# A change to a kernel

A Trainium2 kernel in raw Bass. Each change is traced through the code before it is run; then its result is given, and at the end why.

## The inputs

From the reference program:

~~~python
kernel_name = 'mk_hybrid_d1_jaxref_r4_739cc8'
~~~

The reference program's inputs, by name, type and shape:

~~~text
L0_attn_a_x: float32 [8, 512, 256]
L0_attn_a_attn_W: float32 [256, 512]
L0_attn_a_attn_b: float32 [512]
L0_attn_a_freq_W: float32 [512, 64]
L0_attn_a_freq_b: float32 [64]
L0_attn_a_out_W: float32 [128, 256]
L0_attn_a_out_b: float32 [256]
L0_attn_a_proj_W: float32 [256, 256]
L0_attn_a_proj_b: float32 [256]
L0_attn_a_identity: float32 [256]
L0_attn_b_Wq: float32 [256, 256]
L0_attn_b_Wk: float32 [256, 256]
L0_attn_b_Wv: float32 [256, 256]
L0_attn_b_Wo: float32 [256, 256]
L0_attn_b_gamma: float32 [16]
L0_attn_b_beta: float32 [16]
L0_ffn_Wg: float32 [256, 1024]
L0_ffn_bg: float32 [1024]
L0_ffn_Wu: float32 [256, 1024]
L0_ffn_bu: float32 [1024]
L0_ffn_Wd: float32 [1024, 256]
L0_ffn_bd: float32 [256]
L0_ffn_Wq: float32 [256, 512]
L0_ffn_keys: float32 [4, 64, 2, 64]
L0_ffn_down_embed: float32 [1024, 256]
L0_ffn_up_embed: float32 [1024, 256]
~~~

## The kernel

This version passes the check below. Parts that the changes do not touch are left out, as marked.

~~~python
from contextlib import ExitStack
import math
import concourse.bass as bass
from concourse import mybir
F32 = mybir.dt.float32
F32R = mybir.dt.float32r
BF16 = mybir.dt.bfloat16
U16 = mybir.dt.uint16
I16 = mybir.dt.int16
I32 = mybir.dt.int32
ACT = mybir.ActivationFunctionType
ALU = mybir.AluOpType
AX = mybir.AxisListType
P = 128
B, T, C = 8, 512, 256
KC = C // P
TJ = T // P
# ... lines 18 to 22 left out
DCD, NEXP, H, NKEYS, KPH = 1024, 1024, 4, 64, 8
FC = DCD // P
# ... lines 25 to 38 left out
START = 1
# ... lines 40 to 82 left out
def setup(nc, w, io, sem):
    with ExitStack() as ctx:
# ... lines 85 to 181 left out
        with nc.Block() as block:
            @block.sync
            def _(sp):
# ... lines 185 to 192 left out
                for y in range(2):
                    for a in range(8):
                        sp.dma_start(w.ue[16 * a:16 * a + 16, y:FC:2, :], ue[y, a]).then_inc(w.ue_loaded, 16)
# ... lines 196 to 206 left out
            def _(pool):
# ... lines 208 to 213 left out
                pool.memset(w.first_ones[:, T:2 * T], 0.0).then_inc(bias_cleared, 1)
# ... lines 215 to 267 left out
            def _(dve):
# ... lines 269 to 282 left out
                dve.tensor_scalar(brow[0:1, f0 + NF:f0 + 2 * NF], fq_row[:], 1.0 / TURN, 0.25,
                                  ALU.mult, ALU.add).then_inc(chain, 1)
# ... lines 285 to 298 left out
def add_bias(pe, w, out, name, g, times=1):
    a, b = BIAS[name]
    rows = slice(32 * g, 32 * g + 32)
    parts = spread(w.bias3[rows, a:b], 1, times) if times > 1 else w.bias3[rows, a:b]
    return pe.matmul(out, w.ones3[rows, :], parts, start=True, stop=True)
def scan_attention(nc, w, sem):
    with ExitStack() as ctx:
# ... lines 306 to 316 left out
        whole, turns, wave = tmp("a_whole", [P, T]), tmp("a_turns", [P, T]), tmp("a_wave", [P, T])
        pause, idle = tmp("a_pause", [P, 1]), tmp("a_idle", [P, 1])
        peak, scale = tmp("a_peak", [P, TJ]), tmp("a_scale", [P, TJ, 2])
        S = w.scan_signals
# ... lines 321 to 328 left out
        with nc.Block() as block:
            @block.vector
            def _(dve):
                for b in range(B):
                    dve.wait_ge(w.x_loaded[b], 16)
                def moments(r):
                    for l in range(2):
                        for j in range(TJ):
                            dve.bn_stats(stats[l][:, j, :], w.x[:, bass.ds(r * 2 * TJ + l * TJ + j, 1), :]
                                         ).then_inc(S.stats_ready, 1)
                        dve.wait_ge(S.stats_ready, r * (2 * TJ) + (l + 1) * TJ + START)
                        dve.memset(pause[l][:], 0.0)
                        for j in range(TJ):
                            dve.bn_aggr(mv[l][:, j, :], stats[l][:, j, :]).then_inc(S.mv_ready, 1)
# ... lines 343 to 349 left out
                def a_round(i, last):
# ... lines 351 to 353 left out
                    for s in range(NS):
# ... lines 355 to 358 left out
                        for l in range(2):
# ... lines 360 to 365 left out
                            dve.tensor_scalar(peak[l][:], peak[l][:], 1e-6, None, ALU.add).then_inc(S.peak_eps, 1)
# ... lines 367 to 378 left out
                        if not last and s == 2:
                            moments(i + 1)
                        if not last and s == 4:
                            normalise(i + 1)
                    for l in range(2):
                        dve.wait_ge(S.proj_psum, nth(i, 1, 0, l) + START)
                        xs = w.x[:, bass.ds((i * 2 + l) * TJ, TJ), :].rearrange("p j c -> p (j c)")
                        dve.tensor_tensor(xs, zb[l][:], xs, ALU.add).then_inc(S.x_added, 1)
                moments(0)
# ... lines 388 to 392 left out
            def _(pool):
                with pool.Fori(0, ROUNDS) as i:
                    for l in range(2):
                        pool.wait_ge(S.mv_ready, i * (2 * TJ) + (l + 1) * TJ + START)
                        pool.wait_ge(S.xn_ready, i * (2 * TJ) + START)
                        pool.tensor_tensor(rstd[l][:], mv[l][:, :, 1], w.eps[:, 0:TJ], ALU.add).then_inc(S.var_eps, 1)
# ... lines 399 to 402 left out
            def _(pe):
                def turn_to(l, src, out):
                    for k in range(KC):
                        for j in range(TJ):
                            mm = pe.transpose(out[:, k * T + j * P:k * T + (j + 1) * P],
                                              src[:, j, k * P:(k + 1) * P], w.ident[:])
                    return mm
                def token_biases(l, bz, bg):
                    for n in range(2):
                        add_bias(pe, w, zb[l][:, n * T:(n + 1) * T], bz, n, 2)
                    if bg is not None:
                        add_bias(pe, w, gb[l][:], bg, 2, TJ)
                def tokens(l, lhsT, rz, rg, done):
                    for j in range(TJ):
                        for out, n, r in ((gb[l], P, rg), (zb[l], C, rz)):
                            for k, a in enumerate(lhsT if r is not None else []):
                                mm = pe.matmul(out[:, j * n:(j + 1) * n], a[:, j * P:(j + 1) * P], r[k],
                                               start=False, stop=k == len(lhsT) - 1, skip_group_check=True)
# ... lines 421 to 423 left out
                with pe.Fori(0, ROUNDS) as i:
                    for l in range(2):
                        pe.wait_ge(S.xn_ready, i * (2 * TJ) + (l + 1) * TJ + START)
                        pe.wait_ge(S.x_added, i * 2 + START)
# ... lines 428 to 433 left out
                    for s, n in enumerate(SHIFTS):
                        more = s < NS - 1
                        for l in range(2):
                            pe.matmul(fb[l][:], w.freq_bias[:], w.first_ones[:, T - n:2 * T - n], start=True, stop=True)
                            pe.wait_ge(S.gs_ready, nth(i, NS, s, l) + START)
                            for j in range(TJ):
                                width = min(P, T - j * P - n)
                                if width > 0:
                                    prev = gs[l][:, 2 * j].rearrange("p d n -> p (d n)")
                                    pe.matmul(fb[l][:, j * P + n:j * P + n + width], prev, w.ident[:, 0:width],
                                              start=False, stop=False, is_transpose=width == P, skip_group_check=True)
                            for j in range(TJ):
                                own = gs[l][:, 2 * j + 1].rearrange("p d n -> p (d n)")
                                mm = pe.matmul(fb[l][:, j * P:(j + 1) * P], own, w.ident[:],
                                               start=False, stop=True, is_transpose=True, skip_group_check=True)
                            mm.then_inc(S.f_psum, 1)
                            if l == 0 and s > 0:
                                for _ in range(3):
                                    pe.matmul(zb[l][:, 0:T], w.identb[:], spread(w.selb[:].rearrange("r h a l -> r (h a l)"), 1, 2),
# ... lines 453 to 489 left out
def experts_ffn(nc, w, io, sem, tag):
    with ExitStack() as ctx:
        def tmp(name, shape, dt=F32):
            return ctx.enter_context(nc.sbuf_tensor(f"{tag}_{name}", shape, dt))
        def psum(name, n):
# ... lines 495 to 500 stand in the diff
        xn = tmp("xn", [P, TJ, C])
        hot_x = xn[:].rearrange("p j c -> p (j c)").bitcast(BF16).rearrange("p (g r i) -> p g r i", g=G, i=KPH)
        wgu = [tmp("wg", [P, 2, KC, DCD], F32R), tmp("wu", [P, 2, KC, DCD], F32R)]
        E = tmp("E", [P, 2, H, T])
        mid = tmp("mid", [P, 4, T])
        gate = tmp("gate", [P, 2, T])
        reach = tmp("reach", [P, FC, T])
        hT = tmp("hT", [P, 2, KC, T], F32R)
        sim_row = tmp("sim", [P, TJ * 512])
        sim = sim_row[:].rearrange("p (t q h k) -> p t q h k", q=2, h=H, k=NKEYS)
        scoreT, digitsT = tmp("scoreT", [P, LQ, T]), tmp("digitsT", [P, LQ, T], BF16)
        digits = tmp("digits", [P, LQ, TJ, H, 2 * NHI], BF16)
# ... lines 513 to 518 stand in the diff
        scores = scoreT[:].rearrange("p q (t h r) -> p q t h r", h=H, r=2 * NHI)
        ranking = digitsT[:].rearrange("p q t -> p (q t)").bitcast(F32).rearrange("p (n g i) -> p n g i", g=G, i=KPH)
        top, below, expo = ranking[:, 0:2], ranking[:, 2:4], ranking[:, 4:6]
        idx = tmp("idx", [P, 2, G, KPH], U16)
        spare = E[:, 1].rearrange("p h t -> p (h t)")
# ... lines 524 to 528 left out
        total, ln_total, inv_total, offset, over, highest_sum = (tmp(n, [P, G]) for n in (
            "total", "ln_total", "inv_total", "offset", "over", "highest_sum"))
        idle, pause = tmp("idle", [P, 2]), tmp("pause", [P, 16])
        S = w.ffn_signals[tag]
        ROUNDS = B
        RANK_STEPS = 44
# ... lines 535 to 545 stand in the diff
        start = Turns(prepare, readers, [], [], S)
        def wide(turns, name):
            return two[turns.place(name)]
# ... lines 549 to 551 left out
        def lower_weights(engine, n):
            engine.wait_ge(upper_made, n + 1)
            upper, lower = (wgu[n][:, part].rearrange("p k n -> p (k n)") for part in range(2))
            engine.tensor_tensor(lower, whole_gu[n], upper.bitcast(F32), ALU.subtract).then_inc(weights_split, 1)
        weights_loaded = [sem(f"{tag}_wg_loaded"), sem(f"{tag}_wu_loaded")]
        upper_made, weights_split = sem(f"{tag}_upper_made"), sem(f"{tag}_weights_split")
        with nc.Block() as block:
# ... lines 559 to 564 left out
            def _(dve):
                dve.memset(over_cols[:], 0.0)
                def moments(r, tiles):
                    for j in tiles:
                        dve.bn_stats(stats[:, j, :], w.x[:, bass.ds(r * TJ + j, 1), :]).then_inc(S.stats_ready, 1)
                    dve.wait_ge(S.stats_ready, r * TJ + tiles[-1] + 1 + START)
                    dve.memset(pause[:, 15:16], 0.0)
                    for j in tiles:
                        dve.bn_aggr(mv[:, j, :], stats[:, j, :]).then_inc(S.mv_ready, 1)
                def rest_of_hT(i, turns):
                    dve.wait_ge(*turns.act_has_read(i, ("x", 0)))
                    dve.tensor_tensor(hT[:, 1].rearrange("p k t -> p (k t)"), wide(turns, ("x", 0))[:],
                                      hT[:, 0].rearrange("p k t -> p (k t)").bitcast(F32), ALU.subtract
                                      ).then_inc(S.dve_read, 1)
                def add_x(r):
                    dve.wait_ge(S.mix_used, r * FC + FC + START)
                    xs = w.x[:, bass.ds(r * TJ, TJ), :].rearrange("p j c -> p (j c)")
                    dve.tensor_tensor(xs, acc[:], xs, ALU.add).then_inc(S.x_added, 1)
                def a_round(i, turns, first, last):
# ... lines 584 to 587 left out
                    def link(name, ins):
                        steps[name] = len(steps) + 1
                        ins.then_inc(S.rank_step, 1)
                    def need(name):
                        dve.wait_ge(S.rank_step, i * RANK_STEPS + steps[name] + START)
                    def highest(t):
                        if t % 2 == 0:
                            dve.wait_ge(S.sim_first, i * 2 + t // 2 + 1 + START)
                        else:
                            dve.wait_ge(*steady.act_has_read(i - 1, ("m", t // 2)))
# ... lines 598 to 601 left out
                        link(("top", t), m)
                    def places(t):
# ... lines 604 to 608 left out
                        link(("idx", t), m)
                    def one_hot(t):
# ... lines 611 to 614 left out
                        link(("hot", t), dve.tensor_tensor(hot_y[t % 2], spread(w.iota_lo[:], 1, H),
                                                           spread(lo, 2, NKEYS), ALU.is_equal))
                    def half_code(t):
# ... lines 618 to 621 left out
                        link(("half", t), dve.scalar_tensor_tensor(
                            out=half_codes, in0=words[:, :, :, 2:4], scalar=2.0 ** 64, in1=words[:, :, :, 0:2],
                            op0=ALU.mult, op1=ALU.add))
                    def rank_code(t):
                        need(("half", t))
                        for h in range(H):
                            lo = half_codes[:, h].rearrange("p (q l) n -> p q l n", l=NHI)
                            m = dve.scalar_tensor_tensor(out=digits[:, :, t, h, NHI:], in0=lo[:, :, :, 1],
                                                         scalar=2.0 ** 32, in1=lo[:, :, :, 0], op0=ALU.mult, op1=ALU.add)
# ... lines 631 to 639 stand in the diff
                    places(0)
                    one_hot(0)
                    if not first:
                        add_x(i - 1)
                    for t in range(1, TJ):
                        highest(t)
                        half_code(t - 1)
# ... lines 647 to 654 stand in the diff
                    half_code(TJ - 1)
                    for rect, xs, ys in zip(rects(cand), (top[:, 0, :, 0:2], top[:, 0, :, 2:KPH]),
                                            (top[:, 1], top[:, 1, :, 0:2])):
                        n, m = xs.shape[-1], ys.shape[-1]
                        link(("cand", m), dve.tensor_tensor(rect, spread(xs, 3, m), spread(ys, 2, n), ALU.add))
                    rank_code(TJ - 1)
                    gated(2)
# ... lines 662 to 665 left out
                    link("best", m)
                    gated(3)
# ... lines 668 to 671 left out
                    link("marked", m)
                    link("hot_x", dve.tensor_tensor(hot_x, spread(w.iota_lo[:, 0:NHI, :], 1, G),
                                                    spread(idx[:, 0], 2, NHI), ALU.is_equal))
                    need("marked")
                    link("picked", dve.tensor_scalar(cand, marked, -3.0e38, 2048.0, ALU.is_equal, ALU.mult))
                    gated(4)
                    need("picked")
                    dve.wait_ge(S.expo_ready, i + 1 + START)
                    for rect, out, ys in zip(rects(cand), rects(weight), (expo[:, 1], expo[:, 1, :, 0:2])):
                        link(("weight", ys.shape[-1]), dve.tensor_tensor(out, rect, spread(ys, 2, rect.shape[2]), ALU.mult))
                    with nc.allow_low_precision(reason="whole multiples of 2048 up to 16384"):
                        for rect, rows in zip(rects(cand), (slice(0, 2), slice(2, KPH))):
                            link(("count", rows.start), dve.tensor_reduce(count_code[:, :, rows], rect, AX.X, ALU.add))
                    need(("weight", 2))
                    for rect, rows in zip(rects(weight), (slice(0, 2), slice(2, KPH))):
                        link(("sum", rows.start), dve.tensor_reduce(row_sum[:, :, rows], rect, AX.X, ALU.add))
                    need(("sum", 2))
                    link("rows", dve.tensor_tensor(row_sum, row_sum, expo[:, 0], ALU.mult))
                    need(("count", 2))
                    link("hot_count", dve.tensor_tensor(hot_x, hot_x, spread(count_code[:].bitcast(BF16), 2, NHI), ALU.mult))
                    need("rows")
                    dve.tensor_reduce(total[:], row_sum, AX.X, ALU.add).then_inc(S.total_ready, 1)
                    gated(5)
                    link("beyond", dve.scalar_tensor_tensor(out=beyond, in0=idx[:, 0], scalar=float(NHI), in1=row_sum,
                                                            op0=ALU.is_ge, op1=ALU.mult))
                    need("hot_count")
                    link("four", dve.tensor_tensor(hot_x[:, :, :, 0:4], hot_x[:, :, :, 0:4], hot_x[:, :, :, 4:8], ALU.add))
                    dve.wait_ge(S.total_ready, i + 1 + START)
                    link("inv", dve.reciprocal(inv_total[:], total[:]))
                    need("four")
                    link("two", dve.tensor_tensor(hot_x[:, :, :, 0:2], hot_x[:, :, :, 0:2], hot_x[:, :, :, 2:4], ALU.add))
                    link("over", dve.tensor_reduce(over[:], beyond, AX.X, ALU.add))
                    need("two")
                    of_all = digits[:].rearrange("p q t h r -> p q (t h) r")[:, :, :, 0:NHI]
# ... lines 706 to 719 stand in the diff
                    for part in (range(0, 1), range(1, LQ)):
                        for q in part:
                            m = dve.tensor_tensor(shifted[:, q].rearrange("p (t h) r -> p t h r", h=H), hi,
                                                  spread(offset[:].rearrange("p (t h) -> p t h", h=H), 3, NHI), ALU.subtract)
                        m.then_inc(S.shifted, 1)
                    gated(7)
                    assert len(steps) == RANK_STEPS, steps
                    dve.wait_ge(*turns.filled(i, ("d", 0)))
                    codes = wide(turns, ("d", 0))[:].bitcast(I16).rearrange("p (q t) -> p q t", t=T)
                    dve.tensor_scalar(digitsT[:, 2:4, :], codes[:, 2:4, :], 1.0 / 2048, None, ALU.mult
                                      ).then_inc(S.dve_read, 1)
# ... lines 731 to 749 stand in the diff
                        dve.wait_ge(*turns.act_has_read(i, ("S", u)))
                        dve.wait_ge(*turns.filled(i, ("R", u)))
                        dve.scalar_tensor_tensor(out=two_heads, in0=wide(turns, ("R", u))[:], scalar=PICKED_ABOVE,
                                                 in1=two_heads, op0=ALU.is_gt, op1=ALU.mult).then_inc(S.dve_read, 1)
                        if u == UNITS - 2:
                            last_rows = E[96:P, c % 2, 0]
                            dve.wait_ge(*turns.filled(i, ("o", 0)))
                            dve.wait_ge(*turns.dve_has_read(i, ("R", u)))
                            dve.tensor_tensor(last_rows, wide(turns, ("o", 0))[96:P, 0:T], last_rows, ALU.add
                                              ).then_inc(S.dve_read, 1)
                        if p == 0 and c >= 1:
# ... lines 761 to 771 stand in the diff
                rest_of_hT(0, start)
                lower_weights(dve, 1)
                a_round(0, steady, first=True, last=False)
                with dve.Fori(1, ROUNDS - 1) as i:
                    a_round(i, steady, first=False, last=False)
# ... lines 777 to 779 left out
            def _(pool):
                def deviations(r):
                    pool.wait_ge(S.xn_ready, r * TJ + START)
                    pool.wait_ge(S.mv_ready, r * TJ + TJ + START)
                    pool.tensor_tensor(rstd[:], mv[:, :, 1], w.eps[:, 0:TJ], ALU.add).then_inc(S.var_eps, 1)
# ... lines 785 to 790 left out
                def a_round(i, turns, last):
                    for c in range(FC):
# ... lines 793 to 796 left out
                with pool.Fori(0, ROUNDS - 1) as i:
                    a_round(i, steady, last=False)
                a_round(ROUNDS - 1, final, last=True)
            @block.tensor
            def _(pe):
                def claim(i, turns, name):
                    for wait in turns.free(i, name):
                        pe.wait_ge(*wait)
                    return wide(turns, name)
# ... lines 806 to 810 left out
                def turn_x(i, turns, r):
                    pe.wait_ge(S.xn_ready, r * TJ + TJ + START)
                    out = claim(i, turns, ("x", 0))
                    for k in range(KC):
                        for j in range(TJ):
                            mm = pe.transpose(out[:, k * T + j * P:k * T + (j + 1) * P],
                                              xn[:, j, k * P:(k + 1) * P], w.ident[:])
                    mm.then_inc(S.filled, 1)
                def similarities(i, turns, n):
                    if n == 0:
                        for wait in turns.all_read(i, ("x", 0)):
                            pe.wait_ge(*wait)
                    out = claim(i, turns, ("m", n))
                    for t in (2 * n, 2 * n + 1):
                        mm = three_products(out[:, (t % 2) * 512:(t % 2 + 1) * 512],
# ... lines 826 to 857 stand in the diff
                        for t in range(TJ):
                            mm = pe.transpose(out[:, q * T + t * P:q * T + (t + 1) * P],
                                              digits[:, q, t].rearrange("p h r -> p (h r)"), w.identb[:])
                    mm.then_inc(S.filled, 1)
                    for q in range(LQ):
# ... lines 863 to 868 left out
                        for t in range(TJ):
                            at = q % 2 * T + t * P
# ... lines 871 to 877 stand in the diff
                            mm = pe.matmul(acc[:, j * C:(j + 1) * C], mixed[c % 2][:, j * P:(j + 1) * P],
                                           w.ue[:, c, :], start=False, stop=True, skip_group_check=True)
                        mm.then_inc(S.mix_used, 1)
                    def fill(name, stationary, moving):
# ... lines 882 to 884 left out
                        for h in (u % 2 * 2, u % 2 * 2 + 1):
                            rows = slice(32 * h, 32 * h + 32)
                            mm = pe.matmul(out[:, (h % 2) * T:(h % 2 + 1) * T],
# ... lines 888 to 890 left out
                    pe.wait_ge(*turns.act_has_read(i, ("s", 0)))
                    pe.wait_ge(*turns.act_has_read(i, ("d", 0)))
                    for c in range(FC):
                        if c == FC // 2:
                            pe.wait_ge(*turns.dve_has_read(i, ("z", 0)))
# ... lines 896 to 901 stand in the diff
                                mm = pe.matmul(out[96:P, t * P:(t + 1) * P], over_cols[:, t, :], w.ident[:],
# ... lines 903 to 918 stand in the diff
                pe.wait_ge(w.ue_loaded, 16 * 16)
                with pe.Fori(0, ROUNDS - 1) as i:
                    a_round(i, steady, last=False)
                a_round(ROUNDS - 1, final, last=True)
            @block.scalar
            def _(act):
                def normalise(r):
                    act.wait_ge(S.shift_ready, r + 1 + START)
# ... lines 927 to 936 stand in the diff
                        if t % 2 == 0:
                            act.wait_ge(S.sim_half, r * 2 + t // 2 + 1 + START)
                        else:
                            act.wait_ge(*turns.filled(i, name))
# ... lines 941 to 953 stand in the diff
                    def gates(f):
                        act.wait_ge(*turns.filled(i, ("g", f)))
                        if f >= 2:
                            act.wait_ge(*turns.dve_has_read(i, ("g", f - 2)))
                        act.activation(gate[:, f % 2, :], wide(turns, ("g", f))[:, 0:T], ACT.Silu, bias=w.bg[:, f:f + 1]
# ... lines 959 to 965 stand in the diff
                        gates(f)
                    act.wait_ge(S.total_ready, i + 1 + START)
                    act.activation(ln_total[:], total[:], ACT.Ln, scale=1.0 / 2048).then_inc(S.ln_ready, 1)
                    gates(7)
                    act.activation(idle[:, 1:2], w.eps[:, 0:1], ACT.Exp)
                    act.wait_ge(*turns.filled(i, ("d", 0)))
                    codes = wide(turns, ("d", 0))[:].bitcast(I16).rearrange("p (q t) -> p q t", t=T)
# ... lines 973 to 975 left out
                    act.activation(scoreT[:, 0:2, :].rearrange("p q t -> p (q t)"), wide(turns, ("s", 0))[:], ACT.Copy
                                   ).then_inc(S.act_read, 1)
                    for u in range(UNITS):
                        c, p = u // 2, u % 2
                        act.wait_ge(*turns.filled(i, ("S", u)))
                        if c >= 2 and p == 0:
# ... lines 982 to 993 stand in the diff
                with act.Fori(0, ROUNDS - 1) as i:
                    a_round(i, steady, last=False)
                a_round(ROUNDS - 1, final, last=True)
class Turns:
    def __init__(self, order, readers, before, each, S):
        self.order, self.reader = order, readers
        self.before, self.each = before, each
        self.S = S
    def _count(self, names, engine):
        return len([n for n in names if self.reader[n[0]] in (engine, "both")])
    def place(self, name):
        return (len(self.before) + self.order.index(name)) % 3
    def filled(self, i, name):
        return self.S.filled, i * len(self.each) + len(self.before) + self.order.index(name) + 1 + START
    def read(self, i, name):
        [wait] = self._read_to(i, self.order.index(name))
        return wait
    def act_has_read(self, i, name):
        return self._read_to(i, self.order.index(name))[0]
    def dve_has_read(self, i, name):
        return self._read_to(i, self.order.index(name))[-1]
    def all_read(self, i, name):
        return self._read_to(i, self.order.index(name))
    def _read_to(self, i, at):
        waits = []
        past = self.each if self.each else self.order
        reader = self.reader[(self.order if at >= 0 else past)[at][0]]
        for engine, signal in (("act", self.S.act_read), ("dve", self.S.dve_read)):
            if reader in (engine, "both"):
                extra = (self._count(self.order[:at + 1], engine) if at >= 0
                         else -self._count(past[len(past) + at + 1:], engine))
                waits.append((signal, i * self._count(self.each, engine) + self._count(self.before, engine)
                              + extra + START))
        return waits
    def free(self, i, name):
        at = self.order.index(name) - 3
        return [] if at < 0 and not self.before else self._read_to(i, at)
def linear_attention(nc, w, sem):
    with ExitStack() as ctx:
# ... lines 1033 to 1048 left out
        xn = tmp("xn", [P, TJ, C])
        hT = tmp("hT", [P, KC, T])
# ... lines 1051 to 1056 left out
        qT, kT = tmp("qT", [P, HP, T], F32R), tmp("kT", [P, HP, T], F32R)
        va = tmp("va", [P, TJ, HEADS, VW])
        U = [tmp(f"U{k}", [P, QH, WIDTH[k]]) for k in range(3)]
        y_heads = tmp("y_heads", [P, T])
        den, inv = tmp("den", [P, TJ, QH]), tmp("inv", [P, TJ, QH])
        S = w.attn_signals
# ... lines 1063 to 1065 left out
        prepare = [("x", 0)] + turned + [("v", 0)]
        s = [("s", n) for n in range(2 * UNITS)]
        each = s[0:5] + [("x", 0)] + s[5:] + turned + [("v", 0), ("o", 0), ("p", 0)]
        assert len(each) % 3 == 0
        start = Turns(prepare, readers, [], [], S)
        steady = Turns(each, readers, prepare, each, S)
        final = Turns(s + [("o", 0), ("p", 0)], readers, prepare, each, S)
        def wide(turns, name):
            return two[turns.place(name)]
# ... lines 1075 to 1079 left out
        with nc.Block() as block:
            @block.vector
            def _(dve):
                def moments(r):
                    for j in range(TJ):
                        dve.bn_stats(stats[:, j, :], w.x[:, bass.ds(r * TJ + j, 1), :]).then_inc(S.stats_ready, 1)
                    dve.wait_ge(S.stats_ready, r * TJ + TJ + START)
                    dve.memset(pause[:], 0.0)
                    for j in range(TJ):
                        dve.bn_aggr(mv[:, j, :], stats[:, j, :]).then_inc(S.mv_ready, 1)
# ... lines 1090 to 1094 left out
                def variance(r, t):
                    dve.wait_ge(S.squared, r * TJ + t + 1 + START)
                    dve.tensor_reduce(var[:, t * NG:(t + 1) * NG], squares[:, t % 2], AX.X, ALU.add
                                      ).then_inc(S.var_ready, 1)
                def head_deviations(r, p):
# ... lines 1100 to 1103 left out
                    dve.tensor_scalar(v, v, LN_EPS, None, ALU.add).then_inc(S.rms_step, 1)
# ... lines 1105 to 1110 left out
                    dve.scalar_tensor_tensor(out=y, in0=z, scalar=1.5, in1=y, op0=ALU.add, op1=ALU.mult
# ... lines 1112 to 1125 left out
                def divide(i, g):
                    dve.wait_ge(S.y_turned, i * GROUPS + g + 1 + START)
                    y = aux[:].rearrange("p (t h f) -> p t h f", t=TJ, f=VW)
                    dve.tensor_scalar(den[:], y[:, :, :, FEAT], 1e-5, None, ALU.add).then_inc(S.den_step, 1)
# ... lines 1130 to 1135 left out
                def a_batch(i, turns, last, moments_ahead):
# ... lines 1137 to 1173 left out
                    dve.tensor_tensor(xs, wide(turns, ("p", 0))[:], xs, ALU.add).then_inc(S.dve_read, 1)
                moments(0)
                rows = w.wqk[:].rearrange("p k (g f) -> p k g f", f=FEAT)
                dve.tensor_reduce(mean[:], rows, AX.X, ALU.add).then_inc(centred, 1)
                dve.wait_ge(centred, 1)
                dve.scalar_tensor_tensor(out=rows, in0=spread(mean[:], 3, FEAT), scalar=-1.0 / FEAT, in1=rows,
                                         op0=ALU.mult, op1=ALU.add).then_inc(centred, 1)
# ... lines 1181 to 1196 left out
            def _(pool):
                def deviations(r):
                    pool.wait_ge(S.xn_ready, r * TJ + START)
                    pool.wait_ge(S.mv_ready, r * TJ + TJ + START)
                    pool.tensor_tensor(rstd[:], mv[:, :, 1], w.eps[:, 0:TJ], ALU.add).then_inc(S.var_eps, 1)
# ... lines 1202 to 1220 left out
            def _(pe):
# ... lines 1222 to 1231 left out
                def turn_x(i, turns, r):
                    pe.wait_ge(S.xn_ready, r * TJ + TJ + START)
                    turn(claim(i, turns, ("x", 0)))
# ... lines 1235 to 1268 left out
                def outputs(i, u):
# ... lines 1270 to 1273 left out
                    for kb, at in BLOCKS[k]:
                        for j in range(QH):
                            mm = pe.matmul(yT[32 * j:32 * j + 32, kb * P:T], va[:, kb, QH * g + j, :],
                                           U[k][:, j, at:at + T - kb * P], start=(kb == 0), stop=True,
                                           skip_group_check=(kb > 0))
# ... lines 1279 to 1435 left out
        w.wd, w.ue = sb("wd", [P, FC, C]), sb("ue", [P, FC, C])
# ... lines 1437 to 1471 left out
     io.Wd, io.bd, io.ffn_Wq, io.keys, io.down_embed, io.up_embed) = args
# ... lines 1473 to 1515 left out
~~~

## The check

Each version is built for the chip and then run in the instruction-level simulator with its race detector on. The run must end, and the outputs must be finite and agree with the reference within bounds. A version can fail by a data race, a semaphore race, a deadlock, NaN or inf, wrong values, a read of memory that it has not written, or a refusal by the build. The simulator fills memory that was never written with NaN and refuses most reads of bytes that still belong to an earlier tile.

## Change 1, to the kernel above

~~~diff
--- before.py
+++ after.py
@@ -495,6 +495,9 @@
             return ctx.enter_context(nc.psum_tensor(f"{tag}_{name}", [P, n], F32))
         G = TJ * H
         UNITS = 2 * FC
+        TURN_X_IN = 4
+        FIRST_OUT, RAMP_OUT, LATE_OUT = (0, 1), (4, 5), (6, 7, 2, 3)
+        OUT_ORDER = FIRST_OUT + RAMP_OUT + LATE_OUT
         two, acc = [psum(f"two{n}", 1024) for n in range(3)], psum("acc", TJ * C)
         stats, mv = tmp("stats", [P, TJ, 6]), tmp("mv", [P, TJ, 2])
         rstd, shift = tmp("rstd", [P, TJ]), tmp("shift", [P, TJ])
@@ -513,6 +516,7 @@
         over_cols = tmp("over_cols", [P, TJ, 32])
         whole_gu = [mid[:].rearrange("p f t -> p (f t)"), E[:, 1].rearrange("p h t -> p (h t)")]
         mixed = [mid[:, 0, :], mid[:, 1, :]]
+        gated_at = [mid[:, f, :] for f in range(4)] + [E[:, 0, n, :] for n in range(2)] + mixed
         pairs = [gate[:], mid[:, 2:4, :]]
         hot_y = [E[:, 0, 2 * n:2 * n + 2].rearrange("p h t -> p (h t)").bitcast(BF16).rearrange(
             "p (h k j) -> p h k j", h=H, j=KPH) for n in range(2)]
@@ -535,11 +539,12 @@
         readers = {"x": "both", "m": "act", "r": "act", "g": "both", "d": "both", "s": "act", "z": "dve",
                    "o": "dve", "S": "act", "R": "dve"}
         prepare = [("x", 0), ("m", 0), ("m", 1)]
-        dense = [("r", n) for n in range(4)] + [("g", f) for f in range(FC)]
+        dense = [("g", 0), ("r", 0), ("r", 1), ("g", 1), ("r", 2), ("r", 3)] + [("g", f) for f in range(2, FC)]
         sparse = [("d", 0), ("s", 0), ("z", 0)] + [(n, 2 * c + p) for c in range(FC) for n in "SR" for p in range(2)]
         sparse.insert(len(sparse) - 1, ("o", 0))
         order = dense + sparse
-        each = order + prepare
+        after = order.index(("R", 2 * TURN_X_IN + 1)) + 1
+        each = order[:after] + prepare[:1] + order[after:] + prepare[1:]
         assert len(each) % 3 == 0
         steady = Turns(each, readers, prepare, each, S)
         final = Turns(order, readers, prepare, each, S)
@@ -631,9 +636,9 @@
                         link(("code", t), m)
                     def gated(f):
                         dve.wait_ge(*turns.act_has_read(i, ("g", f)))
-                        if f >= 4:
-                            dve.wait_ge(S.mid_used, i * FC + f - 3 + START)
-                        dve.scalar_tensor_tensor(out=mid[:, f % 4, :], in0=wide(turns, ("g", f))[:, T:2 * T],
+                        if f >= 6:
+                            dve.wait_ge(S.mid_used, i * FC + OUT_ORDER.index(f - 6) + 1 + START)
+                        dve.scalar_tensor_tensor(out=gated_at[f], in0=wide(turns, ("g", f))[:, T:2 * T],
                                                  scalar=w.bu[:, f:f + 1], in1=gate[:, f % 2, :],
                                                  op0=ALU.add, op1=ALU.mult).then_inc(S.dve_read, 1)
                     highest(0)
@@ -647,8 +652,8 @@
                         places(t)
                         rank_code(t - 1)
                         one_hot(t)
-                        if t >= 2:
-                            gated(t - 2)
+                        if t <= 2:
+                            gated(t - 1)
                     dve.tensor_tensor(below, top, top[:, :, :, 0:1].to_broadcast([P, 2, G, KPH]),
                                       ALU.subtract).then_inc(S.below_ready, 1)
                     link("highest_sum", dve.tensor_tensor(highest_sum[:], top[:, 0, :, 0], top[:, 1, :, 0], ALU.add))
@@ -706,14 +711,14 @@
                     link("hi", dve.tensor_tensor(of_all[:, 0].unsqueeze(3), hot_x[:, :, :, 0:1], hot_x[:, :, :, 1:2], ALU.add))
                     need("over")
                     link("share", dve.tensor_tensor(over[:], over[:], inv_total[:], ALU.mult))
-                    dve.wait_ge(S.ln_ready, i + 1 + START)
                     need("hi")
                     dve.tensor_copy(of_all[:, 1:LQ], spread(of_all[:, 0], 1, LQ - 1)).then_inc(S.digits_ready, 1)
-                    link("offset", dve.tensor_tensor(offset[:], highest_sum[:], ln_total[:], ALU.add))
                     gated(6)
                     need("share")
                     link("over_col", dve.tensor_reduce(over_cols[:, :, 31], over[:].rearrange("p (t h) -> p t h", h=H),
                                                        AX.X, ALU.add))
+                    dve.wait_ge(S.ln_ready, i + 1 + START)
+                    link("offset", dve.tensor_tensor(offset[:], highest_sum[:], ln_total[:], ALU.add))
                     need("offset")
                     shifted = scores[:].rearrange("p q t h r -> p q (t h) r")[:, :, :, 0:NHI]
                     hi = sim[:, :, 0, :, 0:NHI]
@@ -731,19 +736,25 @@
                     dve.wait_ge(*turns.filled(i, ("z", 0)))
                     dve.tensor_copy(scoreT[:, 2:4, :].rearrange("p q t -> p (q t)"), wide(turns, ("z", 0))[:]
                                     ).then_inc(S.dve_read, 1)
+                    if not last:
+                        moments(i + 1, range(0, 2))
+                        moments(i + 1, range(2, 4))
                     def mix(c):
                         both = pairs[c % 2]
                         dve.wait_ge(S.heads_added, i * FC + c + 1 + START)
                         dve.tensor_tensor(both[:, 0, :], both[:, 0, :], both[:, 1, :], ALU.add).then_inc(S.mix_step, 1)
                         if c >= 2:
                             dve.wait_ge(S.mix_used, i * FC + c - 1 + START)
+                        else:
+                            dve.wait_ge(S.mid_used, i * FC + OUT_ORDER.index(6 + c) + 1 + START)
                         dve.wait_ge(S.mix_step, i * FC + c + 1 + START)
                         dve.tensor_tensor(mixed[c % 2], both[:, 0, :], reach[:, c, :], ALU.mult).then_inc(S.mix_ready, 1)
                     def add_heads(c):
                         dve.wait_ge(*turns.dve_has_read(i, ("R", 2 * c + 1)))
+                        if c == 1:
+                            dve.wait_ge(S.mid_used, i * FC + FC + START)
                         dve.tensor_tensor(pairs[c % 2], E[:, c % 2, 0:2], E[:, c % 2, 2:4], ALU.add
                                           ).then_inc(S.heads_added, 1)
-                    dve.wait_ge(S.mid_used, i * FC + FC + START)
                     for u in range(UNITS):
                         c, p = u // 2, u % 2
                         two_heads = E[:, c % 2, 2 * p:2 * p + 2].rearrange("p h t -> p (h t)")
@@ -761,11 +772,9 @@
                             add_heads(c - 1)
                         if p == 1 and c >= 1:
                             mix(c - 1)
-                        if not last and u in (3, 5):
-                            moments(i + 1, (range(0, 2), range(2, 4))[(u - 3) // 2])
+                        if not last and u == 2 * TURN_X_IN + 1:
+                            rest_of_hT(i, turns)
                     add_heads(FC - 1)
-                    if not last:
-                        rest_of_hT(i, turns)
                     mix(FC - 1)
                 moments(0, range(0, 2))
                 moments(0, range(2, 4))
@@ -826,32 +835,40 @@
                                             lambda a, k: hT[:, a, k, t * P:(t + 1) * P], lambda a, k: w.wsim[:, a, k, :])
                         mm.then_inc(S.filled if t % 2 else S.sim_half, 1)
                 def a_round(i, turns, last):
-                    for n in range(4):
+                    def reaches(n):
                         out = claim(i, turns, ("r", n))
                         for c in (2 * n, 2 * n + 1):
                             mm = three_products(out[:, (c % 2) * T:(c % 2 + 1) * T],
                                                 lambda a, k: w.deT[:, a, k, c * P:(c + 1) * P],
                                                 lambda a, k: hT[:, a, k, :])
                         mm.then_inc(S.filled, 1)
-                    pe.wait_ge(S.x_added, i + START)
-                    for n in range(2):
-                        add_bias(pe, w, acc[:, n * 512:(n + 1) * 512], "bd", n, 2)
-                    def mlp_out(f):
-                        pe.wait_ge(*turns.dve_has_read(i, ("g", f)))
-                        for j in range(TJ):
-                            mm = pe.matmul(acc[:, j * C:(j + 1) * C], mid[:, f % 4, j * P:(j + 1) * P], w.wd[:, f, :],
-                                           start=False, stop=True, skip_group_check=True)
-                        mm.then_inc(S.mid_used, 1)
-                    pe.wait_ge(weights_split, 2)
-                    for f in range(FC):
+                    def gates(f):
                         out = claim(i, turns, ("g", f))
                         for n, weights in enumerate(wgu):
                             mm = three_products(out[:, n * T:(n + 1) * T], lambda a, k: weights[:, a, k, f * P:(f + 1) * P],
                                                 lambda a, k: hT[:, a, k, :])
                         mm.then_inc(S.filled, 1)
-                        if f >= 2:
-                            mlp_out(f - 2)
-                    mlp_out(FC - 2)
+                    def mlp_out(f):
+                        pe.wait_ge(*turns.dve_has_read(i, ("g", f)))
+                        for j in range(TJ):
+                            mm = pe.matmul(acc[:, j * C:(j + 1) * C], gated_at[f][:, j * P:(j + 1) * P], w.wd[:, f, :],
+                                           start=False, stop=True, skip_group_check=True)
+                        mm.then_inc(S.mid_used, 1)
+                    pe.wait_ge(weights_split, 2)
+                    gates(0)
+                    reaches(0)
+                    reaches(1)
+                    gates(1)
+                    reaches(2)
+                    reaches(3)
+                    pe.wait_ge(S.x_added, i + START)
+                    for n in range(2):
+                        add_bias(pe, w, acc[:, n * 512:(n + 1) * 512], "bd", n, 2)
+                    for f in range(2, FC):
+                        gates(f)
+                        if f in (3, 4):
+                            mlp_out(FIRST_OUT[f - 3])
+                    mlp_out(RAMP_OUT[0])
                     pe.wait_ge(S.digits_ready, i + 1 + START)
                     out = claim(i, turns, ("d", 0))[:].bitcast(BF16)
                     for q in range(LQ):
@@ -871,7 +888,7 @@
                             mm = pe.transpose(out[:, at:at + P], scores[:, q, t].rearrange("p h r -> p (h r)"), w.ident[:])
                         if q % 2:
                             mm.then_inc(S.filled, 1)
-                    mlp_out(FC - 1)
+                    mlp_out(RAMP_OUT[1])
                     def experts(c):
                         pe.wait_ge(S.mix_ready, i * FC + c + 1 + START)
                         for j in range(TJ):
@@ -896,6 +913,10 @@
                         for p in range(2):
                             fill(("S", 2 * c + p), w.sel, scoreT)
                         fill(("R", 2 * c), w.selb, digitsT)
+                        if c < 2:
+                            mlp_out(LATE_OUT[c])
+                        if c == 2:
+                            mlp_out(LATE_OUT[3])
                         if c == FC - 1:
                             out = claim(i, turns, ("o", 0))
                             for t in range(TJ):
@@ -903,16 +924,18 @@
                                                start=True, stop=True)
                             mm.then_inc(S.filled, 1)
                         fill(("R", 2 * c + 1), w.selb, digitsT)
+                        if c == 1:
+                            mlp_out(LATE_OUT[2])
+                        if c == TURN_X_IN and not last:
+                            turn_x(i, turns, i + 1)
+                        if c == FC - 1 and not last:
+                            similarities(i, turns, 0)
                         if c >= 2:
                             experts(c - 2)
                     if not last:
-                        turn_x(i, turns, i + 1)
+                        similarities(i, turns, 1)
                     experts(FC - 2)
-                    if not last:
-                        similarities(i, turns, 0)
                     experts(FC - 1)
-                    if not last:
-                        similarities(i, turns, 1)
                 turn_x(0, start, 0)
                 similarities(0, start, 0)
                 similarities(0, start, 1)
@@ -927,10 +950,11 @@
                     for j in range(TJ):
                         act.activation(xn[:, j, :], w.x[:, bass.ds(r * TJ + j, 1), :], ACT.Identity,
                                        bias=shift[:, j:j + 1], scale=rstd[:, j:j + 1]).then_inc(S.xn_ready, 1)
-                def evacuate(i, turns, r):
+                def upper_of_hT(i, turns):
                     act.wait_ge(*turns.filled(i, ("x", 0)))
                     act.activation(hT[:, 0].rearrange("p k t -> p (k t)"), wide(turns, ("x", 0))[:], ACT.Copy
                                    ).then_inc(S.act_read, 1)
+                def copy_sims(i, turns, r):
                     act.activation(idle[:, 0:1], w.eps[:, 0:1], ACT.Silu)
                     for t in range(TJ):
                         name = ("m", t // 2)
@@ -941,13 +965,17 @@
                         act.activation(sim_row[:, t * 512:(t + 1) * 512],
                                        wide(turns, name)[:, t % 2 * 512:(t % 2 + 1) * 512], ACT.Copy
                                        ).then_inc(S.act_read if t % 2 else S.sim_first, 1)
-                def lower_scores(t):
+                def lower_scores(i, t):
+                    if t % 2 == 0:
+                        act.wait_ge(S.sim_first, i * 2 + t // 2 + 1 + START)
+                    else:
+                        act.wait_ge(*steady.act_has_read(i - 1, ("m", t // 2)))
                     act.activation(scores[:, :, t, :, NHI:].rearrange("p q h l -> p h q l"),
                                    sim[:, t, 1].rearrange("p h (q l) -> p h q l", l=NHI), ACT.Copy
                                    ).then_inc(S.lo_scores, 1)
                 def a_round(i, turns, last):
                     act.wait_ge(S.mix_ready, i * FC + START)
-                    for n in range(4):
+                    def reaches(n):
                         act.wait_ge(*turns.filled(i, ("r", n)))
                         act.activation(reach[:, 2 * n:2 * n + 2, :].rearrange("p c t -> p (c t)"),
                                        wide(turns, ("r", n))[:], ACT.Silu).then_inc(S.act_read, 1)
@@ -959,7 +987,10 @@
                                        ).then_inc(S.act_read, 1)
                     for f in range(4):
                         gates(f)
-                        lower_scores(f)
+                        lower_scores(i, f)
+                        if f < 2:
+                            reaches(2 * f)
+                            reaches(2 * f + 1)
                     act.wait_ge(S.below_ready, i + 1 + START)
                     act.activation(expo, below, ACT.Exp).then_inc(S.expo_ready, 1)
                     for f in range(4, 7):
@@ -982,12 +1013,15 @@
                             act.wait_ge(S.heads_added, i * FC + c - 1 + START)
                         act.activation(E[:, c % 2, 2 * p:2 * p + 2].rearrange("p h t -> p (h t)"),
                                        wide(turns, ("S", u))[:], ACT.Exp).then_inc(S.act_read, 1)
-                        if u == 11 and not last:
+                        if u == 2 * TURN_X_IN - 3 and not last:
                             normalise(i + 1)
+                        if u == 2 * TURN_X_IN + 1 and not last:
+                            upper_of_hT(i, turns)
                     if not last:
-                        evacuate(i, turns, i + 1)
+                        copy_sims(i, turns, i + 1)
                 normalise(0)
-                evacuate(0, start, 0)
+                upper_of_hT(0, start)
+                copy_sims(0, start, 0)
                 for weights, whole, loaded in zip(wgu, whole_gu, weights_loaded):
                     act.wait_ge(loaded, 16)
                     act.activation(weights[:, 0].rearrange("p k n -> p (k n)"), whole, ACT.Copy).then_inc(upper_made, 1)
~~~

### Trace

1. The hunks, in order.
- Constants: `TURN_X_IN = 4`, `OUT_ORDER = (0,1,4,5,6,7,2,3)`.
- `gated_at`: f 0–3 → `mid[:, f]`; 4, 5 → `E[:, 0, 0]`, `E[:, 0, 1]`; 6, 7 → `mid[:, 0]`, `mid[:, 1]`.
- `dense` becomes g0 r0 r1 g1 r2 r3 g2…g7; x0 moves behind R9 in `each`.
- DVE: `gated` writes `gated_at[f]` and waits only for f ≥ 6; `gated(0)`, `gated(1)` run at t = 1, 2; the `ln_ready` wait and `offset` move down; `moments` moves up; the `mid_used` wait is split into `mix` and `add_heads`; `rest_of_hT` runs at u = 9.
- PE: gates and reaches interleave; `mlp_out` follows `OUT_ORDER`; `turn_x` at c = 4; `similarities` earlier.
- ACT: `evacuate` splits; `lower_scores` gains waits; `normalise` at u = 5; `upper_of_hT` at u = 9.

2. Turn order. `each` has 12 + 36 + 3 = 51 entries, and 51 % 3 = 0. Indices: g0 0, r0 1, r1 2, g1 3, r2 4, r3 5, g2–g7 6–11, d0 12, s0 13, z0 14; chunk c holds S2c, S2c+1, R2c, R2c+1 from 15+4c up to chunk 4 and from 16+4c after it; R9 34, x0 35, and the tail is R14, o0, R15, m0, m1. PE fills in that order: `turn_x` after `fill(("R", 9))`, `similarities(0)` after R15. ACT reads g0 r0 r1 g1 r2 r3 g2 g3, and x0 after S9. DVE reads x0 after R9. All three counts agree with `_count`. The number of `link` calls is unchanged, so `RANK_STEPS` holds.

3. `mid_used` order. PE issues `mlp_out` 0, 1 (at f = 3, 4), 4, 5, then 6 (c = 0), 7 (c = 1), 2 (`LATE_OUT[2]`, after R3), 3 (c = 2). That is `OUT_ORDER`. In round 0, `gated(6)` waits for 0+1+1 = 2, the end of `mlp_out(0)`, the reader of `mid[:, 0]`; `gated(7)` waits for 3. `mix(0)` waits for index(6)+2 = 6 and `mix(1)` for 7, the readers of `mixed`. `add_heads(1)` writes `mid[:, 2:4]` after 9, all eight. Each overwrite has its wait.

4. Can these waits form a cycle? `add_heads(1)` runs at u = 4, after the DVE reads R4; `mlp_out(3)` follows `fill(R4)` and needs only g3 read. `gated(0)` needs g0, whose claim (at = −3) waits for R15 of the round before. `add_x(i-1)` comes before `gated(0)` and needs `experts(7)`, which PE issues ahead of `gates(0)`. `mlp_out(4)` waits for `gated(4)`, which does not depend on later PE work. At x0: the claim needs S9 read (index 32), which ACT does before `upper_of_hT`. `turn_x` needs `normalise` at u = 5, fed by the earlier `moments`; the line that increments `shift_ready` is left out. No cycle appears in the printed lines.

5. `gated(4)` writes `E[:, 0, 0]`, the first half of `hot_y[0]` (`E[:, 0, 0:2]`). Are its earlier users done? `one_hot(2)` writes it and `half_code(2)` follows; `rank_code` has `need(("half", t))`, and later `need("marked")` on the same engine precedes `gated(4)`. `gated(5)` comes after more `need` waits. `cand`, `weight` and `marked` are defined in left-out lines next to `spare = E[:, 1]`; their placement is not shown.

6. Who overwrites `E[:, 0, 0:2]` next? ACT at u = 0, after `filled(i, ("S", 0))`. PE issues `mlp_out(RAMP_OUT[0])` and `mlp_out(RAMP_OUT[1])`, the readers of those bytes, before the first `fill`. The Trainium skill, "PSUM — Partial Sum Buffer", states that matmuls start and complete in program order, so the increment on the S0 matmul follows both reads. `mlp_out` itself waits on `dve_has_read(("g", f))` for the data.

7. The removed `dve.wait_ge(S.mid_used, i * FC + FC + START)` also stood in front of `add_heads(0)`, which writes `gate`. The last readers of `gate` are `gated(6)` and `gated(7)` on the DVE. `add_heads(0)` waits for R1 on `dve_read`, a count past g7, so that closes it.

8. `hT` is now rewritten mid-round. Its readers in round i are gates and reaches, all ahead of `turn_x` on PE; `upper_of_hT` waits for `filled(x0)`, and `rest_of_hT` waits for `act_has_read(x0)`, which also separates the two PSUM readers. The prior `similarities` precede all this on PE. `similarities(0)` waits `all_read(x0)`.

9. `xn` aliases `hot_x`. `normalise` at u = 5 follows the wait for `filled(S5)`, index 24; an earlier claim of d0 sits behind `digits_ready`, incremented after `need("hi")`, the last `hot_x` read. In the other direction, `turn_x` completes before m0 is filled, and round i+1 `highest(0)` waits on `sim_first`.

10. `sim_row` is overwritten by `copy_sims`. Its readers include the `shifted` operations and `lower_scores`, both upstream of the `scores` transposes, whose waits are left out and unchanged. New waits in `lower_scores`: round 0, t = 0 waits `sim_first` ≥ 2; t = 1 evaluates `steady.act_has_read(-1, m0)`, which is −each + before + (each − 1) + START = 3 − 1 + 1 = 3, namely x0 and m0 of the start turns. That matches.

11. Does `lower_scores(i, 0)` overwrite `scoreT` too early? It follows `gates(0)`, which waits `filled(g0)`; every S fill reading `scoreT` precedes g0 on PE. `digitsT` as `top`: `highest(0)` waits `sim_first`, downstream of m0, which PE issues after R15. `one_hot(0)` writes `E[:, 0]` after the round before read it in `add_heads(6)`; `mix(6)` waits on `heads_added`, which orders that.

12. Round head. ACT `gates(0)` writes `gate[:, 0]` after `act.wait_ge(S.mix_ready, i * FC + START)`, which covers `mix(6)` and the reads of `reach`. `gated(0)` writes `mid[:, 0]`, read by `experts(6)`; `add_x` has waited `mix_used` for all eight. In round 0 `mid` is `whole_gu[0]`; `pe.wait_ge(weights_split, 2)` now precedes `gates(0)`, so `gated(0)` is covered. `acc` is seeded after the `x_added` wait and before `mlp_out(0)`.

13. `moments(i+1)` earlier: `mv` was last read by `deviations(i)` and the shift step, which feed `normalise(i)`, then `turn_x`, then `rest_of_hT`'s wait on this engine. `offset` reads `highest_sum` after later `need` waits and `ln_total` after `ln_ready`; ACT issues `Ln` after `gates(6)` and does not need `gated(7)`.

14. PSUM banks. `similarities` writes 512-column halves, one bank each, so the t = 0 copy under `sim_half` touches a bank other than the one PE writes. The m0 claim waits for R14; m1 waits for o0. In `final`, S10 takes x0's index and all engines use the same `turns`. No space is added.

15. Weighing. No printed line yields a fault. The riskiest new access is ACT's write of `E[:, 0, 0:2]` at u = 0 against `mlp_out(5)`'s read, closed by `act.wait_ge(*turns.filled(i, ("S", u)))` with matmul order. The residual risk lies in the left-out aliases and Pool steps. The forecast is a pass.

Verdict before the run: it passes the check (chance of passing: 77 in 100).

### Result

The version passed the check. It also gave the right result on a Trainium2 chip.

## Why change 1 passed

A near version failed with a data race:

~~~text
RaceCondition: Single-core race (core 0)
READ(f1_sim) without proper synchronization with prior op WRITE(f1_sim) which is Activation instruction #231, but this READ is only synchronized with Activation instructions through #229.
Prior Instruction I-4853 : ACT Activation wait:S[f1_sim_half]>=R[Activation_tmp_4850] out=[dt.float32@f1_sim_set:[[2048, 128], [1, 512]]] in=[dt.float32@f1_two1_set:[[1024, 128], [1, 512]], 0, 1, 0] func=ActivationFunctionType.Copy  update:S[f1_sim_first]++1
[cut]
~~~

From that version to this one:

~~~diff
--- before.py
+++ after.py
@@ -966,5 +966,9 @@
                                        wide(turns, name)[:, t % 2 * 512:(t % 2 + 1) * 512], ACT.Copy
                                        ).then_inc(S.act_read if t % 2 else S.sim_first, 1)
-                def lower_scores(t):
+                def lower_scores(i, t):
+                    if t % 2 == 0:
+                        act.wait_ge(S.sim_first, i * 2 + t // 2 + 1 + START)
+                    else:
+                        act.wait_ge(*steady.act_has_read(i - 1, ("m", t // 2)))
                     act.activation(scores[:, :, t, :, NHI:].rearrange("p q h l -> p h q l"),
                                    sim[:, t, 1].rearrange("p h (q l) -> p h q l", l=NHI), ACT.Copy
@@ -984,5 +988,5 @@
                     for f in range(4):
                         gates(f)
-                        lower_scores(f)
+                        lower_scores(i, f)
                         if f < 2:
                             reaches(2 * f)
~~~

The weakest place is ACT's read of `sim` in `lower_scores`. `copy_sims` writes `sim_row` on ACT with four activations, t = 0 to 3. The change makes `gates(0)` and `lower_scores` for t = 0 the first ACT work of a round.

In the kernel before the change, four `reach` activations came first. Their wait on `filled` for r3 followed PE's claim of the slot of r0, which waits on `act_read` for r0, an increment issued after every copy. The new `dense` order puts g0 first. Its claim waits only for R15, which the DVE reads, so that chain is gone.

The message shows the outcome: a read of `f1_sim` synchronized "through #229" against the write by #231, I-4853, which updates `f1_sim_first` and reads `f1_two1`, the slot of m0 ((3 + 49) % 3 = 1), so it is the t = 0 copy. The reader is cut from the message. The two versions differ only in the waits of `lower_scores`, which reads `sim`, and with those waits the race is gone.

The rule comes from the message and the repair together: an ACT read of an earlier ACT write needs a wait or an explicit drain. The Trainium skill, "VectorE: DVE Perf Modes", reports such unguarded same-engine reads as stale on trn2 for other instruction pairs. The near version on a chip is not run.

The new waits close it: `act.wait_ge(S.sim_first, i * 2 + t // 2 + 1 + START)` for even t, and `act_has_read(i - 1, ("m", t // 2))` for odd t.

The trace in hindsight. The forecast was right. Step 10 held the deciding lines: it checked the new `lower_scores` waits, and its values 2 and 3 recount correctly. It did not say that they guard an ACT read of an ACT write, and step 15 ranked the `E[:, 0, 0:2]` overwrite above it.

Step 9 is right in "`filled(S5)`, index 24": chunk 2 starts at 15 + 8 = 23, and the order S4, S5 gives 24. Step 10's list of the readers of `sim_row` leaves out `places` and `highest`; `highest` waits on the same copies, and its body is printed only in part.

Steps 4, 5, 10 and 13 rested on left-out lines: `shift_ready`, the placement of `cand`, `weight` and `marked`, the waits of the `scores` transposes, and the shift step. The pass settles those for the check.

To carry over. When a reordering moves an ACT read closer to an ACT write of the same buffer, check which semaphore chain used to order the two and whether it survives. If it does not, the read needs a wait that covers the write, or an explicit drain.
